# A change to a kernel

A Trainium2 kernel in raw Bass. Each change is traced through the code before it is run; then its result is given, and at the end why.

## The inputs

The reference program's inputs, by name, type and shape:

~~~text
x: float32 [12500, 64]
src: int32 [200000]
dst: int32 [200000]
edge_attr_16: float32 [200000, 16]
edge_attr_64: float32 [200000, 64]
edge_weight1: float32 [200000, 1]
node_vec1: float32 [12500, 1]
L0_gnn_Wq: float32 [64, 64]
L0_gnn_bq: float32 [64]
L0_gnn_W_src: float32 [64, 64]
L0_gnn_b_src: float32 [64]
L0_gnn_W_dst: float32 [64, 64]
L0_gnn_W_fc1: float32 [64, 64]
L0_gnn_b_fc1: float32 [64]
L0_gnn_W_fc2: float32 [64, 64]
L0_gnn_b_fc2: float32 [64]
L0_gnn_W_fc3: float32 [64, 64]
L0_gnn_b_fc3: float32 [64]
L0_gnn_W_kv: float32 [64, 128]
L0_gnn_b_kv: float32 [128]
L0_gnn_W_proj: float32 [64, 64]
L0_gnn_b_proj: float32 [64]
L1_gnn_W: float32 [64, 64]
L1_gnn_b: float32 [64]
L2_gnn_weight1: float32 [64, 64]
L2_gnn_weight2: float32 [64, 64]
L3_gnn_W: float32 [64, 64]
L3_gnn_a: float32 [144, 1]
~~~

## The kernel

This version passes the check below. Parts that the changes do not touch are left out, as marked.

~~~python
import concourse.bass as bass
from concourse import mybir
from contextlib import ExitStack
I32 = mybir.dt.int32
F32 = mybir.dt.float32
BF16 = mybir.dt.bfloat16
ALU = mybir.AluOpType
ACT = mybir.ActivationFunctionType
AX = mybir.AxisListType
DVE_ONLY = (mybir.EngineType.DVE,)
POOL_ONLY = (mybir.EngineType.Pool,)
PE_ONLY = (mybir.EngineType.PE,)
# ... lines 13 to 21 left out
G = 4
RING = 4
BODY = G * RING
SG = 8
# ... lines 26 to 42 left out
        self.NG = -(-((chunks + self.blocks * (P - 1)) // P) // BODY) * BODY
# ... lines 44 to 47 left out
def bcast(ap, axis, shape):
    return ap.unsqueeze(axis).to_broadcast(shape)
# ... lines 50 to 78 left out
def sort_edges(nc, sem, counts, D, K, dram, A, Al, krow, KB, fills, fills32):
    T1, NB, NT, NGC, E = D.T1, D.NB, D.NT, D.NG, D.E
    NG = T1 // SG
# ... lines 82 to 84 left out
    with ExitStack() as ctx:
# ... lines 86 to 150 left out
        with nc.Block() as block:
            @block.sync
            def _(sp):
                sp.wait_ge(s_ph, 1)
                for k, name in ((0, "dst"), (1, "src")):
# ... lines 156 to 228 left out
        with ExitStack() as pctx:
# ... lines 230 to 235 left out
            with nc.Block() as block:
# ... lines 237 to 265 left out
                def _(dve):
                    dve.sem_inc(s_h, 2)
                    with dve.Fori(0, NG // 2) as i:
# ... lines 269 to 280 left out
                def _(pe):
# ... lines 282 to 288 left out
                    with pe.Fori(0, NG // 2) as i:
# ... lines 290 to 306 left out
            with nc.Block() as block:
                @block.vector
                def _(dve):
# ... lines 310 to 317 left out
                    step(dve, nc.vector.tensor_copy(nchT[:, :], nps[:, :]))
                    step(dve, nc.vector.tensor_reduce(rows[:, 2:3], nchT[:, :], AX.X, ALU.add))
                    step(dve, nc.vector.tensor_single_scalar(rowi[:, :], rows[:, :], float(P - 1), ALU.add))
                    step(dve, nc.vector.tensor_single_scalar(rowi[:, :], rowi[:, :], 7, ALU.arith_shift_right))
                    nc.vector.tensor_copy(rows[:, :], rowi[:, :]).then_inc(s_d, 1)
                    dve.wait_ge(s_tp, 1)
                    step(dve, nc.vector.tensor_copy(ts[:, :], tps[:, :]))
                    for k, of in ((0, hist[:, 0, :]), (1, nch[:, :]), (2, nchT[:, :])):
                        step(dve, nc.vector.tensor_tensor_scan(base[:, k, :], K.ones[:, :], of, 0.0, ALU.mult, ALU.add))
                        step(dve, nc.vector.tensor_tensor(base[:, k, :], base[:, k, :], of, ALU.subtract))
                        step(dve, nc.vector.tensor_single_scalar(tmp[:, 0:1], ts[:, k:k + 1], float(P), ALU.mult))
                        step(dve, nc.vector.tensor_scalar(base[:, k, :], base[:, k, :], tmp[:, 0:1], None, ALU.add))
                    nc.vector.tensor_copy(tmp[:, 0:1], tmp[:, 0:1]).then_inc(s_nc, 1)
                    dve.wait_ge(s_nt, 2)
                    step(dve, nc.vector.tensor_tensor(dlf[:, :], base[:, 2, :], nps[:, :], ALU.subtract))
                    for part in range(3):
                        step(dve, nc.vector.tensor_copy(K.dl3[:, :, part], dlf[:, :]))
                        if part < 2:
                            step(dve, nc.vector.tensor_tensor(dlf[:, :], dlf[:, :], K.dl3[:, :, part], ALU.subtract))
                    step(dve, nc.vector.tensor_single_scalar(base[:, 1, :], base[:, 1, :], float(SLOTS), ALU.mult))
                    for k, dump in ((0, A_rows), (1, Al_rows)):
                        step(dve, nc.vector.tensor_tensor(base[:, k, :], base[:, k, :], notph[:, k, :], ALU.mult))
                        step(dve, nc.vector.tensor_scalar(tmp[:, :], notph[:, k, :], -float(dump), float(dump), ALU.mult, ALU.add))
                        step(dve, nc.vector.tensor_tensor(base[:, k, :], base[:, k, :], tmp[:, :], ALU.add))
                    for n, (k, c, w) in enumerate(pieces):
                        into = (K.first[:, 0, :], K.cfirst[:, :], bfirst[:, :])[k]
                        row = (K.blk[0:1, 0, :], K.cblk[0:1, 0, :], K.cblk[0:1, 1, :])[k]
                        if c == 0:
                            wait(dve, s_bp, n)
                            nc.vector.tensor_scalar(ge[:, 0:widths[k]], tcol[:, 0:widths[k]], ts[:, k:k + 1], None, ALU.is_ge).then_inc(s_ge, 1)
                        dve.wait_ge(s_bp, n + 1)
                        step(dve, nc.vector.tensor_scalar(into[:, c:c + w], bps[:, 0:w], -1.0, float((NB, D.blocks, D.blocks)[k] - 1), ALU.add, ALU.min))
                        nc.vector.tensor_copy(row[:, c:c + w], into[0:1, c:c + w]).then_inc(s_bc, 1)
                    dve.wait_ge(s_bc, len(pieces))
                    step(dve, nc.vector.tensor_single_scalar(K.first[:, 0, :], K.first[:, 0, :], float(P), ALU.mult))
                    step(dve, nc.vector.tensor_single_scalar(K.cfirst[:, :], K.cfirst[:, :], float(P), ALU.mult))
                    dve.wait_ge(s_dp, 1)
                    step(dve, nc.vector.tensor_copy(K.deg[:, :, :], dps[:, :, 0:NB]))
                @block.tensor
                def _(pe):
                    pe.wait_ge(s_nc, 1)
                    nc.tensor.transpose(nps[:, :], nch[:, :], K.ident[:, :]).then_inc(s_nt, 1)
                    pe.wait_ge(s_d, 1)
                    nc.tensor.matmul(tps[:, :], triU[:, :], rows[:, :], start=True, stop=True).then_inc(s_tp, 1)
                    for k in range(2):
                        m = nc.tensor.transpose(dps[:, k, :], hist[:, 2 * k, :], K.ident[:, :])
                    m.then_inc(s_dp, 1)
                    pe.wait_ge(s_nc, 2)
                    nc.tensor.transpose(nps[:, :], base[:, 1, :], K.ident[:, :]).then_inc(s_nt, 1)
                    for n, (k, c, w) in enumerate(pieces):
                        pe.wait_ge(s_ge, k + 1)
                        wait(pe, s_bc, n)
                        nc.tensor.matmul(bps[:, 0:w], K.ones[:, :], ge[:, c:c + w], start=True, stop=True).then_inc(s_bp, 1)
        look = [ps(f"look{i}", [P, 2, 2, P]) for i in range(LOOKS)]
        cps = [ps(f"cps{u}", [P, 2, P]) for u in range(2)]
        otp = ps("otp", [P, SG, P], BF16)
        xps = [ps(f"xps{u}", [P, 512]) for u in range(2)]
        s_ea = [sem(f"edge_attr_loaded{u}") for u in range(2)]
        s_rb = [sem(f"key_rows_loaded{u}") for u in range(2)]
        s_one, s_kc = sem("sort_onehot"), sem("key_columns")
        s_ot, s_oc = sem("onehot_turned"), sem("onehot_copied")
        s_get, s_upd, s_cs = sem("counters_read"), sem("counters_added"), sem("counters_copied")
        s_pick = sem("slots_picked")
        s_pos = sem("slots_ready")
        s_free = sem("record_slots_free")
        s_xt, s_xc, s_m1, s_h1, s_m2, s_h2, s_m3 = (sem("attr_turned"), sem("attr_copied"), sem("fc1_done"), sem("silu1_done"),
                                                    sem("fc2_done"), sem("silu2_done"), sem("fc3_done"))
        s_p16, s_rec = sem("edge_term_products"), sem("records_ready")
        s_sc = [sem(f"scattered{u}") for u in range(2)]
        NK = len(parts)
        with nc.Block() as block:
            @block.sync
            def _(sp):
                def loads(i, rows_hi, after=None):
                    for u in range(2):
                        g = i * 2 + u
                        if after is not None:
                            sp.wait_ge(s_pick, (after * 2 + u + 1) * PAIRS + LOOKS)
                        for k in range(2):
                            at = krow[k, 0:1, 0:1]
                            sp.dma_start(rowb[:, u, k, :, :].rearrange("p t e -> p (t e)"),
                                         bass.AP(tensor=at.tensor, offset=at.offset + g * (SG * P), ap=[[0, P], [1, SG * P]])).then_inc(s_rb[u], 16)
                        if after is not None:
                            sp.wait_ge(s_xt, after * 2 + u + 1)
                            sp.wait_ge(s_p16, after * 2 + u + 1)
                        for lo, hi in ((0, 112), (112, rows_hi)):
                            for buf, view in ((ea, ea_v), (ea16, ea16_v)):
                                sp.dma_start(buf[lo:hi, u, :, :], view(lo, hi, g)).then_inc(s_ea[u], 16)
                        if after is not None:
                            sp.wait_ge(s_sc[u], (after + 1) * 2 * SG * 16)
                            sp.sem_inc(s_free, 1)
                def view_of(name, width):
                    full = dram[name][0:(P - 1) * T1, :].rearrange("(p t) c -> p t c", t=T1)
                    tail = dram[name][112 * T1:112 * T1 + (P - 113) * T1, :].rearrange("(p t) c -> p t c", t=T1)
                    def view(lo, hi, g):
                        if hi <= P - 1:
                            return full[lo:hi, bass.ds(g * SG, SG), :]
                        return bass.AP(tensor=tail.tensor, offset=tail.offset + g * (SG * width),
                                       ap=[[T1 * width, hi - lo], [width, SG], [1, width]])
                    return view
                ea_v, ea16_v = view_of("edge_attr_64", C), view_of("edge_attr_16", 16)
                full_bodies = D.last_cols // (2 * SG)
                sp.wait_ge(s_fill, 16 * 3)
                loads(0, P)
                if full_bodies > 1:
                    with sp.Fori(0, full_bodies - 1) as i:
                        loads(i + 1, P, i)
                if full_bodies < NG // 2:
                    with sp.Fori(full_bodies - 1, NG // 2 - 1) as i:
                        loads(i + 1, P - 1, i)
                sp.wait_ge(s_fill2, 16 * (len(fills) + len(fills32)))
            def onehots(g, u, part):
                k, h, half = parts[part]
                first = k * PAIRS + half * (PAIRS // 2)
                nc.vector.tensor_tensor(
                    onehot[:, u, h, first:first + PAIRS // 2, :, :], bcast(K.iota4[:, :, 0:2], 1, [P, PAIRS // 2, P, 2]),
                    bcast(hilo[:, bass.ds(g, 1), h, k, half * (SG // 2):(half + 1) * (SG // 2)].rearrange("p o (q t) -> p (o q) t", t=2), 2,
                          [P, PAIRS // 2, P, 2]), ALU.is_equal).then_inc(s_one, 1)
            @block.vector
            def _(dve):
                def weights(g, u):
                    v = 1 - u
                    dve.wait_ge(s_m3, g + 1)
                    nc.vector.tensor_tensor(rec[:, v, :, 0:C], xps[v][:, :].rearrange("p (t c) -> p t c", c=C),
                                            bcast(w1[:, bass.ds(g * SG, SG)], 2, [P, SG, C]), ALU.mult).then_inc(s_rec, 1)
                def counted(p, c):
                    dve.wait_ge(s_upd, p + 2)
                    dve.wait_ge(s_cs, p + 2)
                    nc.vector.tensor_tensor(Csb[:, (c + 2) % 4, :, :], Csb[:, (c + 1) % 4, :, :], cps[(c + 1) % 2][:, :, :],
                                            ALU.add).then_inc(s_cs, 1)
                dve.sem_inc(s_rec, 2)
                dve.sem_inc(s_free, 2)
                nc.vector.tensor_copy(Csb[:, 0, :, :], base[:, 0:2, :]).then_inc(s_cs, 1)
                for part in range(NK):
                    onehots(0, 0, part)
                counted(-1, -1)
                with dve.Fori(0, NG // 2) as i:
                    for u in range(2):
                        g = i * 2 + u
                        dve.wait_ge(s_ea[u], (i + 1) * 64)
                        nc.vector.tensor_tensor(prod16[:, :, :], ea16[:, u, :, :], bcast(a16[:, :], 1, [P, SG, 16]), ALU.mult).then_inc(s_p16, 1)
                        dve.wait_ge(s_rb[u], (i + 1) * 32)
                        dve.wait_ge(s_kc, g + 1)
                        for c in range(PAIRS):
                            p = g * PAIRS + c
                            dve.wait_ge(s_pick, p + LOOKS - 1)
                            for j in (2 * c, 2 * c + 1):
                                odd = j % 2
                                for k in range(2):
                                    nc.vector.scalar_tensor_tensor(junk[:, j % 4, k, 1 - odd:2, :], rowb[:, u, k, j - odd:j + 1, :],
                                                                   keycol[:, u, 1 - k, j:j + 1], earlier[:, 1 - odd:2, :],
                                                                   ALU.is_equal, ALU.mult, accum_out=cnt[:, u, k, j:j + 1])
                            counted(p, c)
                            if c == PAIRS - 1:
                                dve.wait_ge(s_free, g + 1)
                                dve.wait_ge(s_p16, g + 1)
                                nc.vector.tensor_reduce(rec[:, u, :, EC], prod16[:, :, :], AX.X, ALU.add)
                                nc.vector.tensor_copy(rec[:, u, :, DST:DST + 3], keycol[:, u, 1:4, :].rearrange("p k t -> p t k"))
                            dve.wait_ge(s_get, p + 1)
                            for j in (2 * c, 2 * c + 1):
                                for k in range(2):
                                    m = nc.vector.scalar_tensor_tensor(junk[:, j % 4, k, 2, :], look[(u * PAIRS + c) % LOOKS][:, j % 2, k, :], 1.0,
                                                                       tile_onehot(onehot, u, (LO, HI)[k], k, j), ALU.mult, ALU.mult,
                                                                       accum_out=sel[:, u, k, j:j + 1])
                            m.then_inc(s_pick, 1)
                            for part in (2 * c, 2 * c + 1):
                                if part < NK:
                                    onehots(g + 1, 1 - u, part)
                            if c == 1:
                                weights(g, u)
                        dve.wait_ge(s_pick, (g + 1) * PAIRS + LOOKS)
                        nc.vector.tensor_tensor(pos[:, u, :, :], cnt[:, u, :, :], sel[:, u, :, :], ALU.add).then_inc(s_pos, 1)
                weights(NG, NG % 2)
            @block.gpsimd
            def _(pool):
                with pool.Fori(0, NG // 2) as i:
                    for u in range(2):
                        g = i * 2 + u
                        pool.wait_ge(s_pos, g + 1)
                        pool.wait_ge(s_rec, g + 4)
# ... lines 498 to 503 stand in the diff
                for u in range(2):
                    pool.wait_ge(s_sc[u], NG // 2 * 2 * SG * 16)
            @block.scalar
            def _(act):
                def keycols(g, u):
                    nc.scalar.copy(keycol[:, u, :, :], keyf[:, :, bass.ds(g * SG, SG)]).then_inc(s_kc, 1)
                def turn_copy(g, u):
                    act.wait_ge(s_ot, g + 1)
                    nc.scalar.copy(ohT[:, u, :, :], otp[:, :, :]).then_inc(s_oc, 1)
                turn_copy(0, 0)
                keycols(0, 0)
                act.wait_ge(s_kc, 1)
                nc.scalar.activation(warm[:, :], keycol[:, 0, 0, 0:1], ACT.Silu)
                with act.Fori(0, NG // 2) as i:
                    for u in range(2):
                        g = i * 2 + u
                        v = 1 - u
                        act.wait_ge(s_xt, g + 1)
                        nc.scalar.copy(eaT[:, :], xps[u][:, :]).then_inc(s_xc, 1)
                        act.wait_ge(s_m1, g + 1)
                        nc.scalar.activation(h1[:, :], xps[u][:, :], ACT.Silu, bias=bb[:, 0:1]).then_inc(s_h1, 1)
                        act.wait_ge(s_pick, g * PAIRS + LOOKS)
                        keycols(g + 1, v)
                        turn_copy(g + 1, v)
                        act.wait_ge(s_m2, g + 1)
                        nc.scalar.activation(h2[:, :], xps[u][:, :], ACT.Silu, bias=bb[:, 1:2]).then_inc(s_h2, 1)
            @block.tensor
            def _(pe):
                def turn(g, u):
                    wait(pe, s_oc, g)
                    for j in range(SG):
                        m = nc.tensor.transpose(otp[:, j, :], tile_onehot(onehot, u, HI, 0, j), K.identb[:, :])
                    m.then_inc(s_ot, 1)
                def added(c, tiles):
                    for n, (u, j) in enumerate(tiles):
                        m = nc.tensor.matmul(cps[c % 2][:, :, :], tile_onehot(onehot, u, HI, 0, j), lo_and_cell(onehot, u, j),
                                             start=n == 0, stop=n == len(tiles) - 1)
                    m.then_inc(s_upd, 1)
                nc.tensor.matmul(xps[1][:, :], K.zero[:, :], bcast(K.zero[:, :], 1, [P, 4, P]), start=True, stop=True).then_inc(s_m3, 1)
                pe.sem_inc(s_pick, LOOKS)
                pe.wait_ge(s_one, 2)
                turn(0, 0)
                pe.wait_ge(s_one, HALF0)
                added(0, [(0, 0), (0, 1)])
                with pe.Fori(0, NG // 2) as i:
                    for u in range(2):
                        g = i * 2 + u
                        v = 1 - u
                        pe.wait_ge(s_oc, g + 1)
                        pe.wait_ge(s_one, (g + 1) * NK)
                        for c in range(PAIRS):
                            p = g * PAIRS + c
                            if c == PAIRS - 1:
                                pe.wait_ge(s_one, (g + 1) * NK + HALF0)
                            pe.wait_ge(s_cs, p + 1)
                            ahead = (u, 2 * c + 2) if c + 1 < PAIRS else (v, 0)
                            added(c + 1, [ahead, (ahead[0], ahead[1] + 1)])
                            pe.wait_ge(s_pick, p + 1)
                            for j in (2 * c, 2 * c + 1):
                                m = nc.tensor.matmul(look[(u * PAIRS + c) % LOOKS][:, j % 2, :, :], ohT[:, u, j, :], Csb[:, c % 4, :, :],
                                                     start=True, stop=True)
                            m.then_inc(s_get, 1)
                            if c == 0:
                                pe.wait_ge(s_ea[u], (i + 1) * 64)
                                pe.wait_ge(s_rec, g + 2)
                                for q in range(SG // 2):
                                    m = nc.tensor.transpose(xps[u][:, q * P:(q + 1) * P],
                                                            ea[:, u, 2 * q:2 * q + 2, :].rearrange("p t c -> p (t c)"), K.ident[:, :])
                                m.then_inc(s_xt, 1)
                            if c == 1:
# ... lines 574 to 621 left out
        self.sem = s
# ... lines 623 to 641 left out
def wait(eng, s, value):
    if isinstance(value, int) and value <= 0:
        return
    if isinstance(s, Count):
        eng.wait_ge(s.sem, value + s.base)
    else:
        eng.wait_ge(s, value)
def loop(eng, n, body):
    body(0, n == 1)
    if n > 2:
        with eng.Fori(1, n - 1) as i:
# ... lines 653 to 655 left out
def node_stage(nc, counts, D, K, name, kin, weights, widths, feed, evict, table=None, bias=True):
# ... lines 657 to 659 left out
    with ExitStack() as ctx:
# ... lines 661 to 670 left out
        with nc.Block() as block:
# ... lines 672 to 706 left out
            def _(pe):
                def body(i, last):
                    for u in range(2):
# ... lines 710 to 712 left out
                        pe.nop(nofuse=True)
# ... lines 714 to 752 left out
                step = stepper(dve, s_step)
                step(nc.vector.tensor_reduce(m[:, :], K.x[:, :, :], AX.X, ALU.add))
                step(nc.vector.tensor_single_scalar(m[:, :], m[:, :], 1.0 / C, ALU.mult))
                nc.vector.tensor_tensor(K.x[:, :, :], K.x[:, :, :], bcast(m[:, :], 2, [P, NB, C]), ALU.subtract).then_inc(s_c.sem, 1)
                wait(dve, s_sq, 1)
                step(nc.vector.tensor_reduce(v[:, :], sq[:, :, :], AX.X, ALU.add))
                nc.vector.tensor_scalar(v[:, :], v[:, :], 1.0 / C, LN_EPS, ALU.mult, ALU.add).then_inc(s_v.sem, 1)
                wait(dve, s_sd, 1)
                step(nc.vector.reciprocal(v[:, :], v[:, :]))
                nc.vector.tensor_tensor(K.x[:, :, :], K.x[:, :, :], bcast(v[:, :], 2, [P, NB, C]), ALU.mult).then_inc(s_x.sem, 1)
            @block.scalar
            def _(act):
                wait(act, s_c, 1)
                nc.scalar.activation(sq[:, :, :], K.x[:, :, :], ACT.Square).then_inc(s_sq.sem, 1)
                wait(act, s_v, 1)
                nc.scalar.activation(v[:, :], v[:, :], ACT.Sqrt).then_inc(s_sd.sem, 1)
            if out is not None:
                @block.sync
                def _(sp):
                    full = D.N // P
                    wait(sp, s_x, 1)
                    sp.dma_start(out[0:full * P, :].rearrange("(b p) c -> p b c", p=P), K.x[:, 0:full, :]).then_inc(s_out.sem, 16)
                    if D.N > full * P:
                        sp.dma_start(out[full * P:D.N, :], K.x[0:D.N - full * P, full, :]).then_inc(s_out.sem, 16)
                    wait(sp, s_out, 32 if D.N > full * P else 16)
        finished((s_step, 4), *[(s, 1) for s in (s_c, s_sq, s_v, s_sd, s_x)])
def stepper(eng, s):
    n = [0]
    def step(ins):
        n[0] += 1
        ins.then_inc(s.sem if isinstance(s, Count) else s, 1)
        wait(eng, s, n[0])
    return step
def load_nodes(nc, sem, D, K, dram):
    s_z, s_x = sem("nodes_zeroed"), sem("nodes_loaded")
    with nc.Block() as block:
        @block.gpsimd
        def _(pool):
            nc.gpsimd.memset(K.x[:, :, :], 0.0).then_inc(s_z, 1)
        @block.sync
        def _(sp):
            full = D.N // P
            sp.wait_ge(s_z, 1)
            sp.dma_start(K.x[:, 0:full, :], dram["x"][0:full * P, :].rearrange("(b p) c -> p b c", p=P)).then_inc(s_x, 16)
            if D.N > full * P:
                sp.dma_start(K.x[0:D.N - full * P, full, :], dram["x"][full * P:D.N, :]).then_inc(s_x, 16)
            sp.wait_ge(s_x, 32 if D.N > full * P else 16)
def score_edges(nc, sem, counts, D, K, A, tabS, tabD, wkv, al, V):
    NT = D.NT
    n = NT // BODY
    with ExitStack() as ctx:
        def sb(nm, s, d=F32):
            return ctx.enter_context(nc.sbuf_tensor(nm, s, d))
        def ps(nm, s, d=F32):
            return ctx.enter_context(nc.psum_tensor(nm, s, d))
        rec = sb("sc_rec", [P, RING, G, REC])
        idx = sb("sc_idx", [P, RING, G], I32)
        rows = sb("sc_rows", [P, RING, G, C])
        oh = sb("sc_oh", [P, 2, G, P], BF16)
        ohT = sb("sc_ohT", [P, 2, G, P])
        tp = sb("sc_tp", [P, 2, G, C])
        tpT = sb("sc_tpT", [P, 2, G * P])
        kv = sb("sc_kv", [P, RING, G, P])
        qk = sb("sc_qk", [P, 2, G, C])
        ot = ps("sc_ot", [P, G, P], BF16)
        loc = [ps(f"sc_loc{u}", [P, G, P]) for u in range(RING)]
        tt = ps("sc_tt", [P, G * P])
        kvp = [ps(f"sc_kvp{u}", [P, G, P]) for u in range(2)]
        s_ld = [sem(f"sc_loaded{u}") for u in range(RING)]
        s_ga = [sem(f"sc_gathered{u}") for u in range(RING)]
        s_vs = [sem(f"sc_stored{u}") for u in range(RING)]
        s_idx, s_kl, s_oh, s_ot, s_ohT, s_loc, s_sum, s_tp, s_tt, s_tpT, s_kvp, s_kv, s_qk, s_al, s_one = (
            sem("sc_" + x) for x in ("indices", "keys", "onehots", "turned", "turned_copied", "dst_rows", "sums", "messages",
                                     "msg_turned", "msg_copied", "kv_products", "kv_copied", "qk_products", "scores", "ones"))
        recv = A[0:NT * P, :].rearrange("(g j p) c -> p g j c", j=G, p=P)
        vv = V.rearrange("(g p j) c -> p g j c", j=G, p=P)
        with nc.Block() as block:
            @block.sync
            def _(sp):
                def load(i, u):
                    g = i * RING + u
                    wait(sp, s_tp, g - RING + 1)
                    wait(sp, s_idx, g - RING + 1)
                    wait(sp, s_kl, g - RING + 1)
                    sp.dma_start(rec[:, u, :, :], recv[:, bass.ds(g, 1), :, :].rearrange("p o j c -> p (o j) c")).then_inc(s_ld[u], 16)
                def store(i, u):
                    g = i * RING + u
                    sp.wait_ge(s_kv, g + 1)
                    sp.dma_start(vv[:, bass.ds(g, 1), :, :].rearrange("p o j c -> p (o j) c"), kv[:, u, :, C:2 * C]).then_inc(s_vs[u], 16)
                skewed(sp, n, [(3, load), (-2, store)])
                for u in range(RING):
                    sp.wait_ge(s_vs[u], n * 16)
            @block.gpsimd
            def _(pool):
                def gather(i, u):
# ... lines 848 to 855 stand in the diff
            @block.scalar
            def _(act):
                def ids(i, u):
                    g = i * RING + u
                    act.wait_ge(s_ld[u], (i + 1) * 16)
                    wait(act, s_ga[u], i * 16 * G)
                    nc.scalar.copy(idx[:, u, :], rec[:, u, :, SRC]).then_inc(s_idx, 1)
                def copy_onehot(i, u):
                    g = i * RING + u
                    act.wait_ge(s_ot, g + 1)
                    wait(act, s_loc, g - 1)
                    nc.scalar.copy(ohT[:, u % 2, :, :], ot[:, :, :]).then_inc(s_ohT, 1)
                def copy_messages(i, u):
                    g = i * RING + u
                    act.wait_ge(s_tt, g + 1)
                    wait(act, s_kvp, g - 1)
                    nc.scalar.copy(tpT[0:C, u % 2, :], tt[0:C, :]).then_inc(s_tpT, 1)
                def copy_kv(i, u):
                    g = i * RING + u
                    act.wait_ge(s_kvp, g + 1)
                    wait(act, s_qk, g - RING + 1)
                    wait(act, s_vs[u], i * 16)
                    nc.scalar.copy(kv[:, u, :, :], kvp[u % 2][:, :, :]).then_inc(s_kv, 1)
                skewed(act, n, [(3, ids), (2, copy_onehot), (-1, copy_kv), (0, copy_messages)])
            @block.tensor
            def _(pe):
                pe.wait_ge(s_one, 1)
                held = {}
                def turn_onehot(i, u):
                    g = i * RING + u
                    pe.wait_ge(s_oh, g + 1)
                    wait(pe, s_ohT, g)
                    for j in range(G):
                        m = nc.tensor.transpose(ot[:, j, :], oh[:, u % 2, j, :], K.identb[:, :])
                    m.then_inc(s_ot, 1)
                def dst_rows(i, u):
                    g = i * RING + u
                    pe.wait_ge(s_ohT, g + 1)
                    wait(pe, s_qk, g - RING + 1)
                    for j in range(G):
                        m = nc.tensor.matmul(loc[u][:, j, :], ohT[:, u % 2, j, :],
                                             tabD[:, bass.ds(held["b"][(u - 1) % RING * G + j], 1), :].rearrange("p o c -> p (o c)"),
                                             start=True, stop=True)
                    m.then_inc(s_loc, 1)
                def turn_messages(i, u):
                    g = i * RING + u
                    pe.wait_ge(s_tp, g + 1)
                    wait(pe, s_tpT, g)
                    pe.nop(nofuse=True)
                    for j in range(G):
                        m = nc.tensor.transpose(tt[0:C, j * P:(j + 1) * P], tp[:, u % 2, j, :], K.ident[:, :])
                    m.then_inc(s_tt, 1)
                def kv_products(i, u):
                    g = i * RING + u
                    pe.wait_ge(s_tpT, g + 1)
                    wait(pe, s_kv, g - 1)
                    for j in range(G):
                        m = nc.tensor.matmul(kvp[u % 2][:, j, :], tpT[0:C + 1, u % 2, j * P:(j + 1) * P], wkv[0:C + 1, :], start=True, stop=True)
                    m.then_inc(s_kvp, 1)
                def blocks(i):
                    held["b"] = nc.values_load_multi_w_load_instructions(
                        K.blk[0:1, 0, bass.ds(i * BODY + G, BODY)], engines=PE_ONLY, min_val=0, max_val=D.NB - 1, skip_runtime_bounds_check_because=CLAMPED)[1]
                held["b"] = [0] * (3 * G) + list(nc.values_load_multi_w_load_instructions(
                    K.blk[0:1, 0, 0:G], engines=PE_ONLY, min_val=0, max_val=D.NB - 1, skip_runtime_bounds_check_because=CLAMPED)[1])
                skewed(pe, n, [(1, dst_rows), (-1, kv_products), (2, turn_onehot), (0, turn_messages)], blocks)
            @block.vector
            def _(dve):
                def prep(i, u):
                    g = i * RING + u
                    dve.wait_ge(s_ld[u], (i + 1) * 16)
                    nc.vector.tensor_tensor(K.kl[0][:, bass.ds(g * G, G)], rec[:, u, :, DST], K.first[:, 0, bass.ds(g * G, G)],
                                            ALU.subtract).then_inc(s_kl, 1)
                    dve.wait_ge(s_kl, g + 1)
                    wait(dve, s_ot, g - 1)
                    nc.vector.tensor_tensor(oh[:, u % 2, :, :], bcast(K.iota[:, :], 1, [P, G, P]),
                                            bcast(K.kl[0][:, bass.ds(g * G, G)], 2, [P, G, P]), ALU.is_equal).then_inc(s_oh, 1)
                def add_rows(i, u):
                    g = i * RING + u
                    dve.wait_ge(s_loc, g + 1)
                    dve.wait_ge(s_ga[u], (i + 1) * 16 * G)
                    wait(dve, s_tt, g - 1)
                    nc.vector.tensor_tensor(tp[:, u % 2, :, :], rows[:, u, :, :], loc[u][:, :, 0:C], ALU.add).then_inc(s_sum, 1)
                def weigh(i, u):
                    g = i * RING + u
                    dve.wait_ge(s_sum, g + 1)
                    nc.vector.tensor_tensor(tp[:, u % 2, :, :], tp[:, u % 2, :, :], rec[:, u, :, 0:C], ALU.mult).then_inc(s_tp, 1)
                def multiply(i, u):
                    g = i * RING + u
                    dve.wait_ge(s_kv, g + 1)
                    wait(dve, s_al, g - 1)
                    nc.vector.tensor_tensor(qk[:, u % 2, :, :], loc[u][:, :, C:2 * C], kv[:, u, :, 0:C], ALU.mult).then_inc(s_qk, 1)
                def reduce(i, u):
                    g = i * RING + u
                    dve.wait_ge(s_qk, g + 1)
                    nc.vector.tensor_reduce(al[:, bass.ds(g * G, G), :], qk[:, u % 2, :, :].rearrange("p j (h d) -> p j h d", h=HEADS),
                                            AX.X, ALU.add).then_inc(s_al, 1)
                nc.vector.memset(tpT[C:C + 1, :, :], 1.0).then_inc(s_one, 1)
                skewed(dve, n, [(2, prep), (-2, multiply), (0, add_rows), (-2, reduce), (0, weigh)])
        counts.release(*[(s, 16 * n) for s in s_ld + s_vs], (s_one, 1),
                       *[(s, RING * n) for s in (s_idx, s_kl, s_oh, s_ot, s_ohT, s_loc, s_sum, s_tp, s_tt, s_tpT, s_kvp, s_kv, s_qk, s_al)])
def segment_softmax(nc, counts, D, K, name, X, heads, k, carrier, slope=None, last=None):
    NT, NSLOT = D.NT, D.NSLOT
    chunks = D.chunks()
    with ExitStack() as ctx:
        def sb(nm, s, d=F32):
            return ctx.enter_context(nc.sbuf_tensor(f"{name}_{nm}", s, d))
        keyT = sb("key", [P, NT])
        keys = sb("keys", [P, 3, NT])
        pen = sb("pen", [P, 2, NT])
        val = sb("val", [P, NT])
        run = sb("run", [P, 2, NT])
        edge = sb("edge", [P, 2, 2])
        rowv = sb("row", [1, 2, 2, P])
        crow = sb("crow", [1, 2, P + 2])
        carry = sb("carry", [P, 2])
        turn = sb("turn", [P, 2, P])
        turnd = sb("turnd", [P, 2, P])
        sent = sb("sent", [1, 1])
        kd = nc.dram_tensor(f"{name}_keys_dram", (NSLOT + 2,), F32).ap()
        sd = nc.dram_tensor(f"{name}_scores_dram", (NSLOT,), F32).ap()
        md = nc.dram_tensor(f"{name}_maxima_dram", (NSLOT,), F32).ap()
        tps = [ctx.enter_context(nc.psum_tensor(f"{name}_t{u}", [P, P], F32)) for u in range(2)]
        rps = ctx.enter_context(nc.psum_tensor(f"{name}_r", [1, 2, 2, P], F32))
        cps = ctx.enter_context(nc.psum_tensor(f"{name}_c", [P, 2], F32))
        s_a = [counts.get(f"soft_out{u}") for u in range(2)]
        s_b = [counts.get(f"soft_in{u}") for u in range(2)]
        s_t, s_c = counts.get("soft_turned"), counts.get("soft_turn_copied")
        s_st, s_e, s_r, s_cr, s_cp, s_ld, s_v, s_x, s_w = (counts.get(f"soft_{x}") for x in (
            "steps", "ends", "rows", "carry_row", "carry_col", "loaded", "scanned", "exped", "written"))
        s_i = counts.get("soft_init")
        def send(src_of, dst, n0, n_out):
            with nc.Block() as block:
                @block.gpsimd
                def _(pool):
                    carrier.carry(pool, 12)
                @block.tensor
                def _(pe):
                    for q, (c, w) in enumerate(chunks):
                        wait(pe, s_c, n0 + q - 1)
                        nc.tensor.transpose(tps[(n0 + q) % 2][0:w, :], src_of(c, w), K.ident[:, :]).then_inc(s_t.sem, 1)
                @block.vector
                def _(dve):
                    for q, (c, w) in enumerate(chunks):
                        wait(dve, s_t, n0 + q + 1)
                        u = (n_out + q) % 2
                        wait(dve, s_a[u], (n_out + q) // 2 * 16)
                        nc.vector.tensor_copy(turn[0:w, u, :], tps[(n0 + q) % 2][0:w, :]).then_inc(s_c.sem, 1)
                @block.sync
                def _(sp):
                    for q, (c, w) in enumerate(chunks):
                        wait(sp, s_c, n0 + q + 1)
                        u = (n_out + q) % 2
                        sp.dma_start(dst[c * P:(c + w) * P].rearrange("(t p) -> t p", p=P), turn[0:w, u, :]).then_inc(s_a[u].sem, 16)
# ... lines 1009 to 1248 left out
def read_cells(nc, sem, D, K, Al, kbD):
    NG, NCH = D.NG, D.NCH
    bchunks = [(c, min(P, NG - c)) for c in range(0, NG, P)]
    n = NG // BODY
    with ExitStack() as ctx:
# ... lines 1254 to 1269 left out
        def turn_rows(block, what, pieces, dst, base):
# ... lines 1271 to 1283 left out
            def _(sp):
                for q, (c, w) in enumerate(pieces):
                    u = (base + q) % 2
                    sp.wait_ge(s_c, base + q + 1)
                    sp.dma_start(dst[c:c + w, :], rowsb[0:w, u, :]).then_inc(s_st[u], 16)
# ... lines 1289 to 1359 left out
class KeyCarrier:
    def __init__(self, nc, sem, D, K, KB):
        self.nc, self.D, self.K, self.KB = nc, D, K, KB
        self.sent = 0
        self.s_sc = sem("keys_scattered")
    def carry(self, pool, count):
# ... lines 1366 to 1368 left out
        pool.nop(nofuse=True)
        for g in range(self.sent, self.sent + count):
            self.nc.gpsimd.indirect_dma_start(out=self.KB, out_offset=bass.IndirectOffsetOnAxis(ap=self.K.cidx[:, g:g + 1], axis=0),
                                              in_=self.K.keyB[:, g, :], in_offset=None).then_inc(self.s_sc, 16)
        self.sent += count
def turn_keys(nc, sem, D, K, KB, carrier):
    NG = D.NG
# ... lines 1376 to 1379 left out
    with ExitStack() as ctx:
# ... lines 1381 to 1385 left out
        with nc.Block() as block:
            @block.sync
            def _(sp):
                sp.wait_ge(carrier.s_sc, 16 * NG)
# ... lines 1390 to 1411 left out
    return bass.AP(tensor=at.tensor, offset=at.offset + g * (SLOTS * P), ap=[[0, P], [1, SLOTS * P]])
def expand_rows(nc, counts, D, K, name, t3, toA, toB):
# ... lines 1414 to 1416 left out
    with ExitStack() as ctx:
# ... lines 1418 to 1429 left out
        with nc.Block() as block:
            @block.sync
            def _(sp):
                def load(i, u):
                    g = i * RING + u
                    for k, kr, _ in lists:
                        wait(sp, s_oh[k], g - RING + 1)
                        sp.nop(nofuse=True)
# ... lines 1438 to 1449 left out
            def _(pool):
                if toA is not None:
                    for g in range(D.NG):
                        u = g % RING
                        wait(pool, s_ev[0], g + 1)
                        pool.nop(nofuse=True)
                        nc.gpsimd.indirect_dma_start(out=toA, out_offset=bass.IndirectOffsetOnAxis(ap=K.cidx[:, g:g + 1], axis=0),
                                                     in_=stage[0][:, u, :, :].rearrange("p r c -> p (r c)"), in_offset=None).then_inc(s_out[0][u].sem, 16)
# ... lines 1458 to 1502 left out
def sum_rows(nc, counts, D, K, name, acc, fromB, fromA):
# ... lines 1504 to 1506 left out
    with ExitStack() as ctx:
# ... lines 1508 to 1517 left out
        with nc.Block() as block:
# ... lines 1519 to 1528 left out
            def _(pool):
                if fromB is not None:
                    for g in range(D.NG):
                        wait(pool, s_mm[0], g - RING + 1)
                        pool.nop(nofuse=True)
                        nc.gpsimd.indirect_dma_start(out=rows[0][:, g % RING, :, :].rearrange("p r c -> p (r c)"), out_offset=None, in_=fromB,
                                                     in_offset=bass.IndirectOffsetOnAxis(ap=K.cfrom[:, g:g + 1], axis=0)).then_inc(s_in[0][g % RING].sem, 16)
# ... lines 1536 to 1573 left out
def attention_rows(nc, counts, D, K, name, t3, YB, XB, dn):
    W = C + 2
    n = D.NG // RING
    with ExitStack() as ctx:
# ... lines 1578 to 1590 left out
        with nc.Block() as block:
            @block.sync
            def _(sp):
                def load(i, u):
                    g = i * RING + u
                    for k, kr in enumerate((K.krA, K.krB)):
                        wait(sp, s_oh[k], g - RING + 1)
                        sp.nop(nofuse=True)
# ... lines 1599 to 1609 left out
            def _(pool):
# ... lines 1611 to 1613 left out
                for g in range(D.NG):
                    u = g % RING
                    wait(pool, s_ev[0], g + 1)
                    pool.nop(nofuse=True)
                    nc.gpsimd.indirect_dma_start(out=YB, out_offset=bass.IndirectOffsetOnAxis(ap=K.cidx[:, g:g + 1], axis=0),
                                                 in_=stage[0][:, u, :, :].rearrange("p r c -> p (r c)"), in_offset=None).then_inc(s_out[0][u].sem, 16)
# ... lines 1620 to 1673 left out
def attention_maxima(nc, counts, D, K, name, XB, YB, score, tops):
# ... lines 1675 to 1677 left out
    with ExitStack() as ctx:
# ... lines 1679 to 1699 left out
        with nc.Block() as block:
# ... lines 1701 to 1714 left out
            def _(pool):
# ... lines 1716 to 1723 left out
                for q in range(D.NG // QUAD):
                    w = q % 2
                    wait(pool, s_g, q - 1)
                    pool.nop(nofuse=True)
                    for v in range(QUAD):
                        g = q * QUAD + v
                        nc.gpsimd.indirect_dma_start(out=rows[0][:, w, v, :, :].rearrange("p r c -> p (r c)"), out_offset=None, in_=XB,
                                                     in_offset=bass.IndirectOffsetOnAxis(ap=K.cfrom[:, g:g + 1], axis=0)).then_inc(s_in[0][w].sem, 16)
# ... lines 1732 to 1770 left out
            def _(dve):
# ... lines 1772 to 1796 left out
                def maxima(i, u):
                    q = i * RING + u
                    w = u % 2
                    for k in range(2):
                        wait(dve, s_pen, 2 * q + k + 1)
                        for v in range(QUAD):
# ... lines 1803 to 1805 left out
                            dve.nop(nofuse=True)
# ... lines 1807 to 1826 left out
def attention_sums(nc, counts, D, K, name, XB, YB, score, M3, accT):
# ... lines 1828 to 1831 left out
    with ExitStack() as ctx:
# ... lines 1833 to 1853 left out
        with nc.Block() as block:
# ... lines 1855 to 1869 left out
            def _(pool):
                for q in range(D.NG // QUAD):
                    wait(pool, s_msg, (q - 1) * E)
                    pool.nop(nofuse=True)
                    for v in range(QUAD):
                        g = q * QUAD + v
                        nc.gpsimd.indirect_dma_start(out=rows[0][:, q % 2, v, :, :].rearrange("p r c -> p (r c)"), out_offset=None, in_=XB,
                                                     in_offset=bass.IndirectOffsetOnAxis(ap=K.cfrom[:, g:g + 1], axis=0)).then_inc(s_in[0][q % 2].sem, 16)
# ... lines 1878 to 2068 left out
def build(nc, dram, out):
# ... lines 2070 to 2072 left out
    with ExitStack() as ctx:
        def sb(n, s, d):
            return ctx.enter_context(nc.sbuf_tensor(n, s, d))
        def sem(n):
            return ctx.enter_context(nc.semaphore(n))
# ... lines 2078 to 2080 left out
        NG, NCH = D.NG, D.NCH
# ... lines 2082 to 2105 left out
        K.blk = al_scope.enter_context(nc.sbuf_tensor("tile_block", [1, 1, NT + G], I32))
# ... lines 2107 to 2333 left out
~~~

## The check

Each version is built for the chip and then run in the instruction-level simulator with its race detector on. The run must end, and the outputs must be finite and agree with the reference within bounds. A version can fail by a data race, a semaphore race, a deadlock, NaN or inf, wrong values, a read of memory that it has not written, or a refusal by the build. The simulator fills memory that was never written with NaN and refuses most reads of bytes that still belong to an earlier tile. The race detector takes semaphore waits and drains, with what follows from them, as order. Queue order serves between TensorE's matmuls and transposes, except in the row-tile case below; on another engine it does not order a compute instruction's write after an earlier compute instruction's read, whatever the distance. It also counts as data races, when nothing orders them, two engines on one PSUM bank and 32-partition quadrant, reads included; two matmuls from different row tiles of one tiling mode into one bank and quadrant; and two Pool instructions in which different Q7 cores both read or both write the same 16 partitions, the cores being counted from each operand's start partition. A wait on an engine's compute instruction covers its earlier compute instructions. Most reads of SBUF or PSUM bytes last written under another tensor's name are refused, padding included.

## Change 1, to the kernel above

~~~diff
--- before.py
+++ after.py
@@ -498,6 +498,9 @@
                         pool.nop(nofuse=True)
                         for j in range(SG):
                             for k, out, row in ((0, A, rec[:, u, j, :]), (1, Al, rec[:, u, j, DST:DST + 4])):
+                                if 2 * j + k >= 2:
+                                    pool.wait_ge(s_sc[u], i * (2 * SG * 16) + (2 * j + k - 1) * 16)
+                                    pool.nop(nofuse=True)
                                 nc.gpsimd.indirect_dma_start(
                                     out=out, out_offset=bass.IndirectOffsetOnAxis(ap=pos[:, u, k, j:j + 1], axis=0),
                                     in_=row, in_offset=None).then_inc(s_sc[u], 16)
@@ -848,8 +851,12 @@
                     g = i * RING + u
                     pool.wait_ge(s_idx, g + 1)
                     wait(pool, s_sum, g - RING + 1)
-                    pool.nop(nofuse=True)
                     for j in range(G):
+                        if j < 2:
+                            wait(pool, s_ga[(u - 1) % RING], (i - (u == 0)) * (16 * G) + (G - 1 + j) * 16)
+                        else:
+                            wait(pool, s_ga[u], i * (16 * G) + (j - 1) * 16)
+                        pool.nop(nofuse=True)
                         nc.gpsimd.indirect_dma_start(out=rows[:, u, j, :], out_offset=None, in_=tabS,
                                                      in_offset=bass.IndirectOffsetOnAxis(ap=idx[:, u, j:j + 1], axis=0)).then_inc(s_ga[u], 16)
                 skewed(pool, n, [(0, gather)])
~~~

### Trace

1. Hunks in order.
 - Hunk 1 (`sort_edges`, Pool): before each indirect scatter numbered n = `2 * j + k` with n >= 2, it adds a wait on `s_sc[u]` for `i * (2 * SG * 16) + (n - 1) * 16`, and a nop. The buffers `rec`, `pos`, `A` and `Al` are indexed as before.
 - Hunk 2 (`score_edges`, `gather`): the one nop moves inside the `j` loop. Waits are added on `s_ga[(u - 1) % RING]` for j < 2, and on `s_ga[u]` for j >= 2. The DMAs and their increments are unchanged.

2. Hunk 1, reachability. SG = 8, so one (i, u) issues 16 scatters, each `.then_inc(s_sc[u], 16)`, which adds 256.
 - Trip i=0, u=0: n=0 and n=1 go with no wait. n=2 waits for 16, n=3 for 32, n=15 for 224. Before n, exactly n scatters (16n) have been issued, so 16(n-1) is always reachable.
 - Trip i=1, u=0: the base is 256 and n=2 waits for 272, with 18 issued (288).
 - Last trip, i = NG//2 - 1: the same shape on its own base.
 None of these waits depends on work behind it on the Pool queue, so no cycle arises here.

3. Hunk 1, does the wait name one set of increments? At n=2 with i=0, u=0, scatters 0 and 1 are both issued and both add to `s_sc[0]`. Nothing on Pool between them waits for scatter 0, because `if 2 * j + k >= 2` is false for n=1. The wait for 16 is meant as "scatter 0 landed". Scatter 1 can also bring the count to 16, as can a mixture such as 9 from one and 7 from the other. The Trainium skill's DMA page states that each engine posts its own +1 and that two DMAs in flight sharing one semaphore can satisfy an earlier threshold before the earlier one has landed. It also says that nothing orders DMAs across the 16 engines. Sharing the Pool queue therefore does not restore an order.

4. Does a later wait narrow it? At n=3 the wait is 32 with 48 issued. Scatters 0, 1 and 2 are candidates, and any two of them meet it, since the wait at 16 proved none of them in particular. The middle trip n=8 waits for 112 with 128 issued: the same gap of one DMA. The ambiguity is present at every n from 2 to 15, on every schedule.

5. The waits that already existed on `s_sc`. SP has `sp.wait_ge(s_sc[u], (after + 1) * 2 * SG * 16)`, which is 256 for after=0: all 16 scatters. Pool cannot issue the next set for that u earlier, because `pool.wait_ge(s_rec, g + 4)` needs the `rec` writes of that g, which DVE makes after `dve.wait_ge(s_free, g + 1)`. SP raises `s_free` only after the 256. These waits take exact full totals, so they are unambiguous, unlike the new ones. The final Pool wait for `NG // 2 * 2 * SG * 16` is full as well.

6. Could the data suffer? `rec[:, u]` and `pos` reuse is still guarded by the full-total waits, and the new waits only throttle issue. No new buffer access exists, and values would come out as before. The defect is in the synchronisation itself.

7. Hunk 2, first trips. G = 4, RING = 4.
 - i=0, u=0: slot 3 with `i - (u == 0)` = -1 gives -64 + 48 = -16 for j=0 and 0 for j=1. `wait` returns on `value <= 0`. Then j=2 waits `s_ga[0]` >= 16 with 32 issued, and j=3 waits 32 with 48 issued.
 - i=0, u=1: j=0 waits `s_ga[0]` >= 48 with 64 issued; j=1 waits 64, which is full.
 - i=1, u=0: slot 3 gets 48, then 64. j=2 waits `s_ga[0]` >= 80 with 96 issued.
 The last trip keeps the same offsets. All are reachable, so there is no deadlock. The full waits at j=1 are clean; those at j=0, 2 and 3 are met by differing sets of gathers, the same fault as in step 3.

8. Hunk 2, consumers. `add_rows` still waits `s_ga[u]` for `(i + 1) * 16 * G`, all four gathers. Slot reuse of `rows` stays behind `wait(pool, s_sum, g - RING + 1)`, and `idx` reuse behind `wait(act, s_ga[u], i * 16 * G)`. The removed single nop is replaced by one after every wait, so no wait loses its nop.

9. Forecast. No deadlock, unwritten read or new operand shows. The first fault met is in `sort_edges`: the wait for 16 on `s_sc[0]` while two scatters that increment it are outstanding, which different increments can meet. It is certain on every schedule and should be reported as a semaphore race; `score_edges` repeats it. The remaining doubt is whether the detector treats Pool-issued DMAs as completing in order, which the Trainium skill denies.

Verdict before the run: it fails with a semaphore race (chance of passing: 14 in 100).

### Result

The version failed with a semaphore race.

~~~text
SemaphoreRace: Pool (I-1207) waits for semaphore $148 scattered0 >= 16, which can be met by Pool (I-1198) (incremented it to 16) and also by Pool (I-1201) (incremented it to 32): on hardware the wait may pass after either.
~~~

## Trying a fix

Step 3 found it: I-1198 and I-1201 are scatters 0 and 1, I-1207 the wait for 16 on scattered0 before n=2. Increments need separate semaphores per alternating DMA, each waited in full; reindexing `s_sc` by `k` and, for step 7's slip, `s_ga` by `j` adds none.

~~~diff
--- before.py
+++ after.py
@@ -405,5 +405,6 @@
                                 sp.dma_start(buf[lo:hi, u, :, :], view(lo, hi, g)).then_inc(s_ea[u], 16)
                         if after is not None:
-                            sp.wait_ge(s_sc[u], (after + 1) * 2 * SG * 16)
+                            for k in range(2):
+                                sp.wait_ge(s_sc[k], (after * 2 + u + 1) * SG * 16)
                             sp.sem_inc(s_free, 1)
                 def view_of(name, width):
@@ -499,10 +500,9 @@
                         for j in range(SG):
                             for k, out, row in ((0, A, rec[:, u, j, :]), (1, Al, rec[:, u, j, DST:DST + 4])):
-                                if 2 * j + k >= 2:
-                                    pool.wait_ge(s_sc[u], i * (2 * SG * 16) + (2 * j + k - 1) * 16)
-                                    pool.nop(nofuse=True)
+                                pool.wait_ge(s_sc[k], (g * SG + j) * 16)
+                                pool.nop(nofuse=True)
                                 nc.gpsimd.indirect_dma_start(
                                     out=out, out_offset=bass.IndirectOffsetOnAxis(ap=pos[:, u, k, j:j + 1], axis=0),
-                                    in_=row, in_offset=None).then_inc(s_sc[u], 16)
+                                    in_=row, in_offset=None).then_inc(s_sc[k], 16)
                 for u in range(2):
                     pool.wait_ge(s_sc[u], NG // 2 * 2 * SG * 16)
@@ -854,10 +854,10 @@
                     for j in range(G):
                         if j < 2:
-                            wait(pool, s_ga[(u - 1) % RING], (i - (u == 0)) * (16 * G) + (G - 1 + j) * 16)
+                            wait(pool, s_ga[j + 2], g * 16)
                         else:
-                            wait(pool, s_ga[u], i * (16 * G) + (j - 1) * 16)
+                            wait(pool, s_ga[j - 2], (g + 1) * 16)
                         pool.nop(nofuse=True)
                         nc.gpsimd.indirect_dma_start(out=rows[:, u, j, :], out_offset=None, in_=tabS,
-                                                     in_offset=bass.IndirectOffsetOnAxis(ap=idx[:, u, j:j + 1], axis=0)).then_inc(s_ga[u], 16)
+                                                     in_offset=bass.IndirectOffsetOnAxis(ap=idx[:, u, j:j + 1], axis=0)).then_inc(s_ga[j], 16)
                 skewed(pool, n, [(0, gather)])
             @block.scalar
@@ -866,5 +866,6 @@
                     g = i * RING + u
                     act.wait_ge(s_ld[u], (i + 1) * 16)
-                    wait(act, s_ga[u], i * 16 * G)
+                    for j in range(G):
+                        wait(act, s_ga[j], (g - RING + 1) * 16)
                     nc.scalar.copy(idx[:, u, :], rec[:, u, :, SRC]).then_inc(s_idx, 1)
                 def copy_onehot(i, u):
@@ -940,5 +941,6 @@
                     g = i * RING + u
                     dve.wait_ge(s_loc, g + 1)
-                    dve.wait_ge(s_ga[u], (i + 1) * 16 * G)
+                    for j in range(G):
+                        dve.wait_ge(s_ga[j], (g + 1) * 16)
                     wait(dve, s_tt, g - 1)
                     nc.vector.tensor_tensor(tp[:, u % 2, :, :], rows[:, u, :, :], loc[u][:, :, 0:C], ALU.add).then_inc(s_sum, 1)
~~~

Every Pool wait now asks for all increments issued on its semaphore, so each semaphore's DMAs are ordered one after another, and the SP, Scalar and Vector waits on group totals are exact. At most two DMAs stay outstanding. Final totals are unchanged: NG * SG * 16 per `s_sc`, and 64 * n per `s_ga` because G equals RING. Risks are the wait for 0 on the first trip and a left-out use of `s_sc`; both look small. Chance of passing: 85 in 100.

The patched version passed the check.

The run confirms that both functions now pass the check, though it tested neither part alone and the patched version was not run on a chip. The fault is cured. What it gives up is overlap at a group's start: the change let scatters 0 and 1 go unheld, and now they wait too. "Every Pool wait" is true only of the waits on `s_sc` and `s_ga`; `pool.wait_ge(s_pos, g + 1)` is no such wait.

## Why change 1 failed

Among DMA increments of equal size on one semaphore, as here, one that a wait did not count is safe only if it is ordered after the wait or after the increments that the wait counted. Scatter 1 is neither: sharing Pool's queue does not make scatter 0 complete before scatter 1, since nothing orders DMAs across the 16 engines, as the Trainium skill's DMA page states. Before the change, the printed waits on `s_sc` and `s_ga` asked only for full group totals.

On a chip the early pass is real. In the printed code, though, these partial waits only throttle issue; reuse of `rec` and `pos` rested on the full 256. So data harm is unlikely, but not run.

The trace in hindsight. The forecast was right. Step 3 decided it, and step 4 extends it correctly: n=8 waits for 112 with 128 issued.

The result settles step 9's doubt: the detector does not take Pool-issued DMAs as completing in order.

Step 7's second fault in `score_edges` was not reached by the failing run, so no message confirms it. Its arithmetic holds: `s_ga[0]` >= 16 with 32 issued, 80 with 96 issued. The patched version lacks it: `s_ga` is indexed by `j`, and each gather waits for all that was issued on the semaphore of the gather two before it. Step 7's trips assume that `skewed`, left out, calls `gather` in order.

To carry over. When a throttle is added to DMAs that share one semaphore, compare each wait's value with the total issued by then: a threshold short of that total can be met by different DMAs, unless the increments it leaves out are ordered after those it counts. To wait for one of two DMAs in flight that nothing orders, give each its own semaphore; DMAs that are only waited for together may share one.
